# Expert FFN stage moved from 256-token to 512-token tiles, with its buffers, PSUM banks and waits laid out anew

A Trainium2 kernel in raw Bass, reviewed for correctness before it was run.

## The reference

~~~python
import numpy as np
import jax
import jax.numpy as jnp
def _softmax(x, axis=-1):
    return jax.nn.softmax(x, axis=axis)
def _gelu(x):
    return jax.nn.gelu(x, approximate=True)
def _silu(x):
    return jax.nn.silu(x)
def _sigmoid(x):
    return jax.nn.sigmoid(x)
def _layernorm(x, axis=-1, eps=1e-05):
    m = jnp.mean(x, axis=axis, keepdims=True)
    v = jnp.var(x, axis=axis, keepdims=True)
    return (x - m) / jnp.sqrt(v + eps)
def _scatter_add(tgt, idx, src, axis=0):
    return tgt.at[idx].add(src)
def _segment_sum(src, seg, n):
    return jax.ops.segment_sum(src, seg, n)
kernel_name = 'mk_gnn_ffn_d1_gnn_r8_99539a'
def setup_inputs(seed: int=0):
    np.random.seed(seed)
    _w = jnp.asarray
    def _rec_inputs():
        import jax
        import jax.numpy as jnp
        _gk = jax.random.key(seed)
        x = -0.0002117 + 1 * jax.random.normal(jax.random.fold_in(_gk, 1), (12500, 256), jnp.float32)
        src = jax.random.randint(jax.random.fold_in(_gk, 2), (200000,), 0, 12500, jnp.int32)
        dst = jax.random.randint(jax.random.fold_in(_gk, 3), (200000,), 0, 12500, jnp.int32)
        _o = jnp.argsort(dst, stable=True)
        src = src[_o]
        dst = dst[_o]
        return (x, src, dst)
    x, src, dst = _rec_inputs()
    def _L0_gnn_setup():
        import jax, jax.numpy as jnp
        import numpy as np
        N_NODES = 12500
        N_EDGES = 400000
        IN_FEATS = 256
        OUT_FEATS = 256
        key = jax.random.key(seed)
        k1, k2, k3, k4 = jax.random.split(key, 4)
        x = jax.random.normal(k1, (N_NODES, IN_FEATS), dtype=jnp.float32)
        edge_index = jax.random.randint(k2, (2, N_EDGES), 0, N_NODES, dtype=jnp.int64)
        bound = 1.0 / np.sqrt(2 * IN_FEATS)
        W = jax.random.uniform(k3, (OUT_FEATS, 2 * IN_FEATS), minval=-bound, maxval=bound, dtype=jnp.float32)
        b = jax.random.uniform(k4, (OUT_FEATS,), minval=-bound, maxval=bound, dtype=jnp.float32)
        return {'x': x, 'edge_index': edge_index, 'W': W, 'b': b}
    _L0_gnn_all = _L0_gnn_setup()
    _L0_gnn_in = {k: v for k, v in _L0_gnn_all.items() if k in ('W', 'b')}
    del _L0_gnn_all
    def _L0_ffn_setup():
        import jax, jax.numpy as jnp
        import numpy as np
        NUM_EXPERTS = 8
        TOP_K = 2
        B, S, D = (8, 1024, 256)
        def _moe(tokens, router_w, w1, b1, w2, b2):
            N = tokens.shape[0]
            E = router_w.shape[0]
            logits = tokens.astype(jnp.float32) @ router_w.astype(jnp.float32).T
            probs = jax.nn.softmax(logits, axis=-1)
            rw, re = jax.lax.top_k(probs, TOP_K)
            if TOP_K > 1:
                rw = rw / jnp.maximum(rw.sum(-1, keepdims=True), 1e-12)
            rw = rw.astype(tokens.dtype)
            combine = jnp.zeros((N, E), tokens.dtype).at[jnp.arange(N)[:, None], re].set(rw)
            out = tokens
            for e in range(E):
                h = jax.nn.gelu(tokens @ w1[e] + b1[e], approximate=False)
                y = h @ w2[e] + b2[e]
                out = out + combine[:, e:e + 1] * y
            return out
        key = jax.random.key(seed)
        ks = jax.random.split(key, 4)
        scale = 1.0 / np.sqrt(D).astype(np.float32)
        return {'input_embeddings': jax.random.normal(ks[0], (B, S, D), jnp.float32), 'router_w': jax.random.normal(ks[1], (NUM_EXPERTS, D), jnp.float32) * scale, 'w1': jax.random.normal(ks[2], (NUM_EXPERTS, D, D), jnp.float32) * scale, 'b1': jnp.zeros((NUM_EXPERTS, D), jnp.float32), 'w2': jax.random.normal(ks[3], (NUM_EXPERTS, D, D), jnp.float32) * scale, 'b2': jnp.zeros((NUM_EXPERTS, D), jnp.float32)}
    _L0_ffn_all = _L0_ffn_setup()
    _L0_ffn_in = {k: v for k, v in _L0_ffn_all.items() if k in ('router_w', 'w1', 'b1', 'w2', 'b2')}
    del _L0_ffn_all
    return {'x': x, 'src': src, 'dst': dst, 'L0_gnn_W': _L0_gnn_in['W'], 'L0_gnn_b': _L0_gnn_in['b'], 'L0_ffn_router_w': _L0_ffn_in['router_w'], 'L0_ffn_w1': _L0_ffn_in['w1'], 'L0_ffn_b1': _L0_ffn_in['b1'], 'L0_ffn_w2': _L0_ffn_in['w2'], 'L0_ffn_b2': _L0_ffn_in['b2']}
def reference(x, src, dst, L0_gnn_W, L0_gnn_b, L0_ffn_router_w, L0_ffn_w1, L0_ffn_b1, L0_ffn_w2, L0_ffn_b2):
    import jax
    import jax.numpy as jnp
    def _L0_gnn_ref(x, edge_index, W, b):
        import jax, jax.numpy as jnp
        import numpy as np
        N_NODES = 12500
        N_EDGES = 400000
        IN_FEATS = 256
        OUT_FEATS = 256
        dst, src = (edge_index[0], edge_index[1])
        agg = jnp.zeros_like(x).at[dst].set(x[src])
        h = jnp.concatenate((x, agg), axis=-1)
        return h @ W.T + b
    def _L0_ffn_ref(input_embeddings, router_w, w1, b1, w2, b2):
        import jax, jax.numpy as jnp
        import numpy as np
        NUM_EXPERTS = 8
        TOP_K = 2
        B, S, D = (8, 1024, 256)
        def _moe(tokens, router_w, w1, b1, w2, b2):
            N = tokens.shape[0]
            E = router_w.shape[0]
            logits = tokens.astype(jnp.float32) @ router_w.astype(jnp.float32).T
            probs = jax.nn.softmax(logits, axis=-1)
            rw, re = jax.lax.top_k(probs, TOP_K)
            if TOP_K > 1:
                rw = rw / jnp.maximum(rw.sum(-1, keepdims=True), 1e-12)
            rw = rw.astype(tokens.dtype)
            combine = jnp.zeros((N, E), tokens.dtype).at[jnp.arange(N)[:, None], re].set(rw)
            out = tokens
            for e in range(E):
                h = jax.nn.gelu(tokens @ w1[e] + b1[e], approximate=False)
                y = h @ w2[e] + b2[e]
                out = out + combine[:, e:e + 1] * y
            return out
        b, s, d = input_embeddings.shape
        tokens = input_embeddings.reshape(b * s, d)
        return _moe(tokens, router_w, w1, b1, w2, b2).reshape(b, s, d)
    edge_index = jnp.stack([src, dst])
    x = x + _L0_gnn_ref(_layernorm(x, axis=-1), edge_index, L0_gnn_W, L0_gnn_b)
    x = x + _L0_ffn_ref(_layernorm(x, axis=-1)[None], L0_ffn_router_w, L0_ffn_w1, L0_ffn_b1, L0_ffn_w2, L0_ffn_b2)[0]
    return x
_drawn_inputs = setup_inputs
def setup_inputs(seed=0):
    import zlib
    import numpy as np
    out = dict(_drawn_inputs(seed))
    spreads = {'L0_ffn_b1': (0.0, 0.349), 'L0_ffn_b2': (0.0, 0.1)}
    factors = {}
    for name, (base, spread) in spreads.items():
        noise = np.random.default_rng([zlib.crc32(name.encode()), seed]).standard_normal(out[name].shape)
        drawn = base * np.exp(spread * noise) if base else spread * noise
        out[name] = jnp.asarray(drawn.astype(out[name].dtype))
    for name, factor in factors.items():
        out[name] = (out[name] * factor).astype(out[name].dtype)
    return out
~~~

## The kernel before

This version passed the check below.

Parts that the change does not touch are left out, as marked.

~~~python
import concourse.bass as bass
from concourse import mybir
from concourse.alu_op_type import AluOpType as ALU
from contextlib import ExitStack
P = 128
N = 12500
D = 256
E = 8
EDGES = 200000
T = (N + P - 1) // P
TAIL = N - (T - 1) * P
NP = T * P
CH = 125
NCH = EDGES // CH
GC = 32
NG = NCH // GC
BITS = 7
EXP0 = 16
POW0 = 4 * 6
GA = 6
H1, H2 = 4, 25
TP = H1 * H2
assert TP >= T
KEY = 16384
B = 7
NB = T // B
XT = 256
RB = 14
R = 1 << RB
assert R >= NP + XT
NT = (2 * NP + E * (XT - 1)) // XT + 1
DUMMY = NT - 2 * NP // XT
ROWS = E * R + DUMMY * XT
SCALE = 64.0
EPS = 1e-5
class Count:
    def __init__(self, eng, sem):
        self.eng, self.sem, self.base, self.n = eng, sem, 0, 0
    def start(self, base):
        self.base, self.n = base, 0
    def done(self, instruction):
        instruction.then_inc(self.sem, 1)
        self.n += 1
    def settle(self):
        self.eng.wait_ge(self.sem, self.base + self.n)
def gnn_moe(nc, x, src_cols, edge_rows, wg, bg, rw, w1, b1, w2, b2, out):
    f32, f16, bf16, i32, u16, u8 = (mybir.dt.float32, mybir.dt.float16, mybir.dt.bfloat16, mybir.dt.int32, mybir.dt.uint16,
                               mybir.dt.uint8)
    ACT = mybir.ActivationFunctionType
    AX = mybir.AxisListType
    ds = bass.ds
    SIZE = {f32: 4, i32: 4, f16: 2, bf16: 2, u16: 2}
    agg_rows = nc.dram_tensor("agg_rows", [NP + P, D], f32).ap()
    tok_rows = nc.dram_tensor("tok_rows", [ROWS, 2 * D], f16).ap()
    y_rows = nc.dram_tensor("y_rows", [NT * XT, D], f32).ap()
    ctx = ExitStack()
    with ctx:
        def sb(name, shape, dt):
            return ctx.enter_context(nc.sbuf_tensor(name, shape, dt))
        def sem(name):
            return ctx.enter_context(nc.semaphore(name))
        xs = sb("xs", [P, T, D], f32)
        w1s = sb("w1s", [P, 2, E, 2, D], f16)
        w2s = sb("w2s", [P, 2, E, 2, D], f16)
        wgs = sb("wgs", [P, 2, 2, 2 * D], f16)
        rws = sb("rws", [P, 2, E], f32)
        b1s = sb("b1s", [P, E, 2], f32)
        bgs = sb("bgs", [P, D], f32)
        ident = sb("ident", [P, P], f32)
        identh = sb("identh", [P, P], f16)
        mv = sb("mv", [P, T, 2], f32)
        rstd = sb("rstd", [P, T], f32)
# ... lines 73 to 83 left out
        comb = sb("comb", [P, 2, T], f32)
        cnt = sb("cnt", [P, E], f32)
        tab = sb("tab", [P, 2, NT], i32)
        x32 = sb("x32", [P, 2, D], f32)
        pow2 = sb("pow2", [P, NG], i32)
        kcode = sb("kcode", [P, CH], f32)[:, :]
        tri = sb("tri", [P, P], bf16)[:, :]
        ones = sb("ones", [P, P], bf16)[:, :]
        rank = sb("rank", [P, E], f32)[:, :]
        eoff = sb("eoff", [P, E], f32)[:, :]
        zero8 = sb("zero8", [P, E], f32)[:, :]
        msk = sb("msk", [P, B + 1, E], bf16)[:, :, :]
        zt = sb("zt", [P, 2, 2 * D], f16)
        zrow = sb("zrow", [P, E], i32)
        nt8 = sb("nt8", [P, E], i32)[:, :]
        ntf = sb("ntf", [P, E], f32)[:, :]
        cend = sb("cend", [P, E], f32)[:, :]
        jidx = sb("jidx", [P, NT], f32)[:, :]
        tej = sb("tej", [P, NT], f32)[:, :]
        tst = sb("tst", [P, NT], f32)[:, :]
        start = sb("start", [P, E], f32)[:, :]
        yidx = sb("yidx", [P, 2, 2, B], i32)
        arena_bytes = 60000
        arena = sb("arena", [P, arena_bytes], u8)
        class Arena:
            def __init__(self):
                self.at = 0
            def take(self, shape, dt):
# ... lines 112 to 115 left out
                self.at += (n + 31) // 32 * 32
                assert self.at <= arena_bytes, self.at
                names = "abcd"[:len(shape) - 1]
                if len(names) > 1:
# ... lines 120 to 143 left out
        wst = one.take([P, 2, D], f32)
        onesh = one.take([P, P], f16)
        brow = one.take([P, D], f16)
        bpart = xn[0:1, :, :].rearrange("p a d -> p (a d)").bitcast(f16)[:, 0:3 * D].rearrange("p (n d) -> p n d", d=D)
        brest = pb[0:1, 0, :]
        two = Arena()
# ... lines 150 to 158 left out
        pg = three.take([P, 2, B, D], f32)
        thl = three.take([P, 2, B, 2 * D], f16)
        t32 = three.take([P, B, D], f32)
        tT = three.take([P, 2, D], f32)
        lg = three.take([P, B, E], f32)
        lex = three.take([P, B, E], f32)
        pr = three.take([P, B, E], f32)
        tmp = three.take([P, B, E], f32)
        oh1 = three.take([P, B, E], f32)
        oh2 = three.take([P, B, E], f32)
        pos = three.take([P, B, E], f32)
        r7 = three.take([P, 8, B], f32)
        sidx = three.take([P, 2, 2, B], i32)
        pidx = three.take([P, 2, B], i32)
        four = Arena()
        xd = four.take([P, 2, 2, 2 * D], f16)
        xT = four.take([P, 2, 2, 2, XT], f16)
        h32 = four.take([P, 2, 2, XT], f32)
        hh = four.take([P, 2, 2, XT], f16)
        hl = four.take([P, 2, 2, XT], f16)
        yb = four.take([P, 2, 2, D], f32)
        four.at = (max(three.at, four.at) + 31) // 32 * 32
        tge = four.take([P, NT, E], f32)
        which = four.take([P, 2 * T], i32)
        whichf = four.take([P, 2 * T], f32)
        chosen = four.take([P, 2 * T, E], f32)
        b2s = four.take([P, E, D], f32)
        five = Arena()
        yg = five.take([P, 2, 2, B, D], f32)
        bank = [ctx.enter_context(nc.psum_tensor(f"bank{i}", [P, 512], f32)) for i in range(8)]
        s_src, s_small, s_wg = sem("s_src"), sem("s_small"), sem("s_wg")
        s_x = [sem(f"s_x{i}") for i in range(NB // 2)]
        s_wst = [sem("s_wst0"), sem("s_wst1")]
# ... lines 192 to 216 left out
        scattered = [sem("scattered0"), sem("scattered1")]
        zrow_ready, zeros_stored, dummies_stored = sem("zrow_ready"), sem("zeros_stored"), sem("dummies_stored")
        tab_ready, zt_ready = sem("tab_ready"), sem("zt_ready")
        xd_full = [sem("xd_full0"), sem("xd_full1")]
        xt4_ready, xt4_hi, xt4_lo, h_ready, gelu_ready, hh_ready, hl_ready, y_ready, y_taken = (
            sem(n) for n in ("xt4_ready", "xt4_hi", "xt4_lo", "h_ready", "gelu_ready", "hh_ready", "hl_ready",
                             "y_ready", "y_taken"))
        y_stored = [sem("y_stored0"), sem("y_stored1")]
        experts_done, yidx_ready = sem("experts_done"), sem("yidx_ready")
# ... lines 226 to 232 left out
        def _(sp):
            sp.dma_start(srcs, src_cols).then_inc(s_src, 16)
            sp.dma_start(bgs[:, :], bg.rearrange("(a d) -> a d", a=1).broadcast_to([P, D])).then_inc(s_small, 16)
            sp.dma_start(rws[:, :, :].rearrange("p a e -> p (a e)"), rw).then_inc(s_small, 16)
            sp.dma_start(b1s[:, :, :].rearrange("p a e -> p (a e)"), b1).then_inc(s_small, 16)
            sp.dma_start(wgf, wg).then_inc(s_wg, 16)
            for c in range(len(s_x)):
                n = x_chunk if c < len(s_x) - 1 else x_chunk - 1
                sp.dma_start(xs[:, c * x_chunk:c * x_chunk + n, :], tokens(x, c * x_chunk, n)).then_inc(s_x[c], 16)
            sp.wait_ge(zeroed, 1)
            sp.dma_start(xs[0:TAIL, T - 1, :], x[(T - 1) * P:N, :]).then_inc(s_x[-1], 16)
            sp.wait_ge(s_small, 48)
            sp.dma_start(agg_rows[NP:NP + P, :], bgs[:, :]).then_inc(s_brow, 16)
            sp.wait_ge(zt_ready, 1)
            for j in range(DUMMY):
                sp.dma_start(tok_rows[E * R + j * XT:E * R + (j + 1) * XT, :].rearrange("(h p) d -> p h d", p=P),
                             zt[:, :, :]).then_inc(dummies_stored, 16)
            sp.wait_ge(brow_zeroed, 1)
            sp.wait_ge(bparts_ready, 1)
            for n in range(3):
                sp.dma_start(brow[n:n + 1, :], bpart[:, n, :]).then_inc(s_brows, 16)
            def load_weight(w, e, c):
                sp.dma_start(wst[:, c, :], w[ds(e, 1), c * P:(c + 1) * P, :].rearrange("e k f -> k (e f)")
                             ).then_inc(s_wst[c], 16)
            def store_agg(i):
                for k in range(2):
                    sp.wait_ge(agg_copied, 2 * i + k + 1)
                    sp.dma_start(agg_rows[ds((2 * i + k) * P, P), :], pb[:, k, :]).then_inc(agg_stored[k], 16)
            def store_and_load(i, c, w, e):
# ... lines 262 to 274 left out
            with sp.Fori(4 * E - 2, T // 2) as i:
                store_agg(i)
            sp.wait_ge(zrow_ready, 1)
            sp.dma_start(b2s.rearrange("p a e -> p (a e)"),
                         b2.rearrange("e d -> (e d)").rearrange("(a n) -> a n", a=1).broadcast_to([P, E * D])
                         ).then_inc(s_b2, 16)
            sp.wait_ge(dummies_stored, 16 * DUMMY)
            for k in range(2):
                sp.wait_ge(scattered[k], 16 * 2 * B * (NB // 2))
            for e in range(E):
                row = sp.value_load(zrow[0:1, e:e + 1], min_val=0, max_val=E * R - XT)
                sp.dma_start(tok_rows[ds(row, XT), :].rearrange("(h p) d -> p h d", p=P),
                             zt[:, :, :]).then_inc(zeros_stored, 16)
            sp.wait_ge(zeros_stored, 16 * E)
            sp.wait_ge(tab_ready, 1)
            def load_tile(j, k):
                row = sp.value_load(tab[0:1, 1, ds(j, 1)], min_val=0, max_val=ROWS - XT)
                sp.dma_start(xd[:, k, :, :],
                             tok_rows[ds(row, XT), :].rearrange("(h p) d -> p h d", p=P)).then_inc(xd_full[k], 16)
            def store_tile(j, k):
                sp.wait_ge(y_taken, j + 1)
                sp.dma_start(y_rows[ds(j * XT, XT), :].rearrange("(h p) d -> p h d", p=P),
                             yb[:, k, :, :]).then_inc(y_stored[k], 16)
            for j in range(2):
                load_tile(j, j)
            for j in range(2):
                sp.wait_ge(xt4_ready, j + 1)
                load_tile(j + 2, j)
            with sp.Fori(0, NT // 2 - 2) as i:
                for k in range(2):
                    sp.wait_ge(xt4_ready, 2 * i + k + 3)
                    load_tile(2 * i + k + 4, k)
                    store_tile(2 * i + k, k)
            for j in range(NT - 4, NT):
                store_tile(j, j % 2)
            for k in range(2):
                sp.wait_ge(y_stored[k], 16 * (NT // 2))
            sp.sem_inc(experts_done, 1)
            with sp.Fori(0, NB - 1) as b:
# ... lines 314 to 320 left out
        def _(pool):
# ... lines 322 to 325 left out
            for j in range(GC):
                gp.memset(weigh[:, j // 2, :, j % 2], 2.0 ** (BITS * j + EXP0 - 127)).then_inc(iota_ready, 1)
            gp.memset(zt[:, :, :], 0.0).then_inc(zt_ready, 1)
            gp.memset(onesh, 1.0).then_inc(consts_ready, 1)
            did.done(gp.iota(pow2[:, :].bitcast(f32), [[1, NG]], POW0 // 4, 0, allow_small_or_imprecise_dtypes=True))
# ... lines 331 to 337 left out
            did.settle()
            gp.tensor_scalar(pow2[:, :], pow2[:, :].bitcast(f32), float(4 << 23), None, ALU.mult).then_inc(consts_ready, 1)
            for m in (ident, identh):
                gp.affine_select(out=m[:, :], in_=m[:, :], compare_op=ALU.not_equal, fill=1.0, base=0,
# ... lines 342 to 358 left out
            def add_self(i):
                for k in range(2):
                    pool.wait_ge(self_copied, 2 * i + k + 1)
                    xt_ = xs[:, ds(2 * i + k, 1), :].rearrange("p a d -> p (a d)")
                    gp.tensor_tensor(xt_, xt_, sf[:, k, :], ALU.add).then_inc(self_added, 1)
            gp.iota(kcode, [[KEY, CH]], KEY, 0, allow_small_or_imprecise_dtypes=True).then_inc(consts3_ready, 1)
            did.done(gp.memset(tri, 1.0))
# ... lines 366 to 407 left out
            def scatter_tokens(b, k):
                pool.wait_ge(sidx_ready, b + 1)
                pool.sem_inc(turn, 1)
                for s in range(B):
                    for r in range(2):
                        gp.indirect_dma_start(tok_rows, bass.IndirectOffsetOnAxis(sidx[:, k, r, s:s + 1], 0),
                                              thl[:, k, s, :], None).then_inc(scattered[k], 16)
            gather_agg(0, 0)
            gather_agg(1, 1)
# ... lines 417 to 435 left out
        def _(act):
            sc = nc.scalar
            def scale_group(g):
                act.wait_ge(last_taken, g + 1)
                v = vbuf[:, ds(g, 1), :].rearrange("p a t -> p (a t)")
                sc.activation(v.bitcast(bf16), v, ACT.Copy, scale=pow2[:, ds(g, 1)].bitcast(f32)).then_inc(scaled, 1)
            SA = GA - 2
            act.wait_ge(iota_ready, 2 + GC)
# ... lines 444 to 447 left out
            act.wait_ge(iota_ready, 2 + GC)
            sc.activation(rstd[:, :], mv[:, :, 1], ACT.Sqrt, bias=eps[:, :]).then_inc(std_ready, 1)
            act.wait_ge(ln_ready, 1)
            act.wait_ge(s_brows, 48)
            def normalise(i):
                for k in range(2):
                    t = 2 * i + k
                    sc.activation(xn[:, k, :], xs[:, ds(t, 1), :].rearrange("p a d -> p (a d)"), ACT.Identity,
                                  bias=nmr[:, ds(t, 1)], scale=rstd[:, ds(t, 1)]).then_inc(xn_ready, 1)
            def take_transposed(i, first):
                for k in range(2):
                    act.wait_ge(xt_ready, 2 * i + k + 1)
                    sc.activation(xh[:, k, :], bank[k][:, 0:D], ACT.Copy).then_inc(xh_ready, 1)
                    if not first:
                        act.wait_ge(xl_ready, 2 * i + k - 1)
                    sc.activation(x32[:, k, :], bank[k][:, 0:D], ACT.Copy).then_inc(x32_ready, 1)
            def take_products(i, k, first):
                act.wait_ge(g_ready, 2 * i + k + 1)
                if not first:
                    act.wait_ge(agg_stored[k], 16 * i)
                sc.activation(pb[:, k, :], bank[5 + k][:, 0:D], ACT.Copy, scale=1.0 / SCALE).then_inc(agg_copied, 1)
                if not first:
                    act.wait_ge(self_added, 2 * i + k - 1)
                sc.activation(sf[:, k, :], bank[2 + k][:, 0:D], ACT.Copy, scale=1.0 / SCALE).then_inc(self_copied, 1)
            def pair_step(i, first, ahead, group):
                take_products(i, 0, first)
# ... lines 474 to 490 left out
            def deviations(b):
                act.wait_ge(var_ready, b + 2)
                sc.activation(rstd[:, ds(b * B, B)], mv[:, ds(b * B, B), 1], ACT.Sqrt,
                              bias=eps[:, :]).then_inc(std_ready, 1)
            def tokens_of(b):
                act.wait_ge(ln_ready, b + 2)
                for s in range(B):
                    t = b * B + s
                    sc.activation(t32[:, s, :], xs[:, ds(t, 1), :].rearrange("p a d -> p (a d)"), ACT.Identity,
                                  bias=nmr[:, ds(t, 1)], scale=rstd[:, ds(t, 1)]).then_inc(t_ready, 1)
                for s in range(B):
                    act.wait_ge(tt_ready, b * B + s + 1)
                    sc.activation(tT[:, s % 2, :], bank[s % 2][:, 0:D], ACT.Copy).then_inc(ttc_ready, 1)
            def exponentials(b):
                act.wait_ge(ldiff_ready, b + 1)
                sc.activation(lex, lg, ACT.Exp).then_inc(lexp_ready, 1)
            deviations(0)
            tokens_of(0)
            with act.Fori(0, NB - 1) as b:
                deviations(b + 1)
                exponentials(b)
                tokens_of(b + 1)
            exponentials(NB - 1)
            act.wait_ge(tab_ready, 1)
            def take_tokens(j, k, first):
                act.wait_ge(xt4_ready, j + 1)
                if not first:
                    act.wait_ge(h_ready, j - 1)
                sc.activation(xT[:, k, 0, :, :].rearrange("p a b -> p (a b)"),
                              bank[k][:, :].bitcast(f16)[:, 0:2 * XT], ACT.Copy).then_inc(xt4_hi, 1)
            def hidden(j, k, first):
                e = act.value_load(tab[0:1, 0, ds(j, 1)], min_val=0, max_val=E - 1)
                act.wait_ge(h_ready, j + 1)
                if not first:
                    act.wait_ge(hl_ready, j - 1)
                for c in range(2):
                    last = sc.activation(h32[:, k, c, :], bank[2 + k][:, c * XT:(c + 1) * XT], ACT.Gelu,
                                         bias=b1s[:, ds(e, 1), c], scale=1.0 / SCALE)
                last.then_inc(gelu_ready, 1)
            def step_of_two(i, first):
                for k in range(2):
                    take_tokens(2 * i + k + 2, k, False)
                    hidden(2 * i + k + 1, 1 - k, first and k == 0)
            take_tokens(0, 0, True)
            take_tokens(1, 1, True)
            hidden(0, 0, True)
            step_of_two(0, True)
            with act.Fori(1, NT // 2 - 1) as i:
                step_of_two(i, False)
            hidden(NT - 1, 1, False)
        @block.tensor
        def _(pe):
            mm = nc.tensor.matmul
            pe.wait_ge(consts_ready, 7)
            def group_of_chunks(g, k, first):
# ... lines 546 to 548 left out
                for c in range(GC):
                    last = mm(bank[4][:, 0:TP], oh_lo[:, k, c // 2, :, c % 2], oh_hi[:, c // 2, :, c % 2],
                              start=(c == 0), stop=(c == GC - 1))
                last.then_inc(onehots_used, 1)
            def node_linear(i, k, first):
                pe.wait_ge(xh_ready, 2 * i + k + 1)
# ... lines 555 to 559 left out
                for c in range(2):
                    for a, w in ((xh, 0), (xh, 1), (xl, 0)):
# ... lines 562 to 564 left out
                        n += 1
                mm(bank[5 + k][:, 0:D], onesh, brow, start=False, stop=True).then_inc(g_ready, 1)
            def node_transposes(i, first):
                for k in range(2):
# ... lines 569 to 571 left out
                    for c in range(2):
                        last = nc.tensor.transpose(bank[k][:, c * P:(c + 1) * P], xn[:, k, c * P:(c + 1) * P],
                                                   ident[:, :])
                    last.then_inc(xt_ready, 1)
            def pair_step(i, first):
                node_transposes(i + 1, False)
# ... lines 578 to 596 left out
            def logits(b, first):
                for s in range(B + 1):
                    if s < B:
# ... lines 600 to 602 left out
                        for c in range(2):
                            last = nc.tensor.transpose(bank[s % 2][:, c * P:(c + 1) * P],
                                                       t32[:, s, c * P:(c + 1) * P], ident[:, :])
                        last.then_inc(tt_ready, 1)
                    if s >= 1:
                        q = s - 1
                        pe.wait_ge(ttc_ready, b * B + q + 1)
                        for c in range(2):
                            last = mm(bank[2][:, q * E:(q + 1) * E], tT[:, q % 2, c * P:(c + 1) * P], rws[:, c, :],
                                      start=(c == 0), stop=(c == 1))
                last.then_inc(lg_ready, 1)
            def places_of(b):
                pe.wait_ge(msk_ready, b + 1)
                places = bank[3][:, 0:(B + 1) * E]
                mm(places, tri, msk.rearrange("p a e -> p (a e)"), start=True, stop=False)
                for s in range(B):
                    n = B - s
                    last = mm(bank[3][:, (s + 1) * E:(B + 1) * E].rearrange("p (a e) -> p a e", e=E), ones,
                              msk[:, s:s + 1, :].broadcast_to([P, n, E]), start=False, stop=(s == B - 1))
                last.then_inc(pos_ready, 1)
            logits(0, True)
            with pe.Fori(0, NB - 1) as b:
                places_of(b)
                logits(b + 1, False)
            places_of(NB - 1)
            pe.wait_ge(tab_ready, 1)
            pe.wait_ge(w_prep, 4 * E)
            def tile_in(i, k, j, first):
                pe.wait_ge(xd_full[k], 16 * i + 16)
                if not first:
                    pe.wait_ge(xt4_hi, j - 1)
                    pe.wait_ge(xt4_lo, j - 1)
                for w in range(2):
                    flip = bank[k + 6 * w][:, :].bitcast(f16)
                    for c in range(2):
                        for h in range(2):
                            at = c * XT + h * P
                            last = nc.tensor.transpose(flip[:, at:at + P],
                                                       xd[:, k, h, w * D + c * P:w * D + (c + 1) * P], identh[:, :])
                last.then_inc(xt4_ready, 1)
            def expert_of(j):
                return pe.value_load(tab[0:1, 0, ds(j, 1)], min_val=0, max_val=E - 1)
            def tile_hidden(j, k, e, first):
                pe.wait_ge(xt4_hi, j + 1)
                pe.wait_ge(xt4_lo, j + 1)
                if not first:
                    pe.wait_ge(gelu_ready, j - 1)
                for f in range(2):
                    n = 0
                    for c in range(2):
                        for w, a in ((0, 0), (0, 1), (1, 0)):
                            last = mm(bank[2 + k][:, f * XT:(f + 1) * XT],
                                      w1s[:, w, ds(e, 1), c, f * P:(f + 1) * P].rearrange("p a f -> p (a f)"),
                                      xT[:, k, a, c, :], start=(n == 0), stop=(n == 5))
                            n += 1
                last.then_inc(h_ready, 1)
            def tile_out(j, k, e, first):
                pe.wait_ge(hh_ready, j + 1)
                pe.wait_ge(hl_ready, j + 1)
                if not first:
                    pe.wait_ge(y_taken, j - 1)
                n = 0
                for c in range(2):
                    for a, w in ((hh, 0), (hl, 0), (hh, 1)):
                        for h in range(2):
                            last = mm(bank[4 + k][:, h * D:(h + 1) * D], a[:, k, c, h * P:(h + 1) * P],
                                      w2s[:, w, ds(e, 1), c, :].rearrange("p a d -> p (a d)"),
                                      start=(n == 0 and h == 0), stop=(n == 5 and h == 1))
                        n += 1
                last.then_inc(y_ready, 1)
            def step_of_two(i, first):
                e = [expert_of(2 * i), expert_of(2 * i + 1), expert_of(2 * i + 2)]
                for k in range(2):
                    j = 2 * i + k
                    tile_in(i + 1, k, j + 2, False)
                    tile_hidden(j + 1, 1 - k, e[k + 1], first and k == 0)
                    tile_out(j, k, e[k], first)
            tile_in(0, 0, 0, True)
            tile_in(0, 1, 1, True)
            tile_hidden(0, 0, expert_of(0), True)
            step_of_two(0, True)
            with pe.Fori(1, NT // 2 - 1) as i:
                step_of_two(i, False)
            e = [expert_of(NT - 2), expert_of(NT - 1)]
            tile_hidden(NT - 1, 1, e[1], False)
            tile_out(NT - 2, 0, e[0], False)
            tile_out(NT - 1, 1, e[1], False)
        @block.vector
        def _(dve):
            ve = nc.vector
            did = Count(dve, vec_done)
# ... lines 694 to 696 left out
            dve.wait_ge(s_src, 16)
            step(ve.tensor_scalar(part, srcs, P - 1, None, ALU.bitwise_and))
            step(ve.tensor_copy(lo7, part))
            step(ve.tensor_scalar(srcs, srcs, 7, None, ALU.logical_shift_right))
            step(ve.tensor_scalar(part, srcs, 41.0, None, ALU.mult))
            step(ve.tensor_scalar(part, part, 10, None, ALU.logical_shift_right))
            did.done(ve.tensor_copy(hi1, part))
            did.done(ve.scalar_tensor_tensor(hi2, part, -float(H2), srcs, ALU.mult, ALU.add))
            dve.wait_ge(s_small, 48)
            step(ve.tensor_scalar(brest, bgs[0:1, :], SCALE, None, ALU.mult))
            for n in range(3):
                step(ve.tensor_copy(bpart[:, n, :], brest))
# ... lines 709 to 737 left out
            def high_onehots(g, first):
# ... lines 739 to 749 left out
                for a in range(H1):
                    last = ve.tensor_tensor(oh_hi[:, :, a * H2:(a + 1) * H2, :], oh_2,
                                            oh_1[:, :, a:a + 1, :].broadcast_to([CH, GC // 2, H2, 2]), ALU.mult)
                last.then_inc(onehots_ready, 1)
            def take_group(g):
                dve.wait_ge(onehots_used, g + 1)
                sums = bank[4][:, 0:T].bitcast(u16).rearrange("p (t h) -> p t h", h=2)
                ve.tensor_scalar(vbuf[:, ds(g, 1), :].rearrange("p a t -> p (a t)"), sums[:, :, 1], 7, None,
                                  ALU.logical_shift_right).then_inc(last_taken, 1)
            def group(g, k, first, base):
                did.start(base)
# ... lines 761 to 778 left out
            did.settle()
            ve.scalar_tensor_tensor(nmr[:, :], mv[:, :, 0], -1.0, rstd[:, :], ALU.mult, ALU.mult).then_inc(ln_ready, 1)
            before += 1
            with dve.Fori(GA // 2, NG // 2) as i:
# ... lines 783 to 850 left out
            def normaliser(b):
                dve.wait_ge(std_ready, b + 2)
                rb, nb = rstd[:, ds(b * B, B)], nmr[:, ds(b * B, B)]
                step(ve.reciprocal(rb, rb))
                ve.scalar_tensor_tensor(nb, mv[:, ds(b * B, B), 0], -1.0, rb, ALU.mult, ALU.mult).then_inc(ln_ready, 1)
            def split_tokens(b, k, i, first):
                dve.wait_ge(t_ready, b * B + B)
# ... lines 858 to 865 left out
            def token_batch(b, k, i, first, more, ahead):
# ... lines 867 to 908 left out
                for r, v in ((0, c1), (1, c2)):
                    did.done(ve.tensor_copy(sidx[:, k, r, :], v))
                    did.done(ve.tensor_copy(slots[:, r, ds(b * B, B)], v))
                did.done(ve.tensor_tensor(base8[:, :], base8[:, :], bank[3][:, B * E:(B + 1) * E], ALU.add))
                did.settle()
                dve.sem_inc(sidx_ready, 1)
# ... lines 915 to 926 left out
                for k in range(2):
                    did.start(start3 + (2 * i + k) * PER3)
                    token_batch(2 * i + k, k, i, False, True, True)
            did.start(start3 + (NB - 4) * PER3)
            token_batch(NB - 4, 0, NB // 2 - 2, False, True, True)
            token_batch(NB - 3, 1, NB // 2 - 2, False, True, False)
            token_batch(NB - 2, 0, NB // 2 - 1, False, True, False)
            token_batch(NB - 1, 1, NB // 2 - 1, False, False, False)
            step(ve.tensor_copy(zrow[:, :], base8[:, :]))
            dve.sem_inc(zrow_ready, 1)
            step(ve.tensor_tensor(cnt[:, :], base8[:, :], eoff, ALU.subtract))
            step(ve.tensor_scalar(nt8, cnt[:, :], float(XT - 1), None, ALU.add))
            step(ve.tensor_scalar(nt8, nt8, 8, None, ALU.logical_shift_right))
            step(ve.tensor_copy(ntf, nt8))
            step(ve.tensor_tensor_scan(cend, ntf, zero8, 0.0, ALU.add, ALU.add))
            step(ve.tensor_copy(cnt[:, :], cend))
            step(ve.tensor_copy(base8[:, :], ntf))
            step(ve.tensor_tensor_scan(jidx, one8[:, :].broadcast_to([P, NT]), zcol[:, :].broadcast_to([P, NT]), -1.0, ALU.add,
                                       ALU.add))
            step(ve.tensor_tensor(tge, cnt[:, :].unsqueeze(1).broadcast_to([P, NT, E]),
                                  jidx.unsqueeze(2).broadcast_to([P, NT, E]), ALU.is_le))
            step(ve.tensor_reduce(tej, tge, AX.X, ALU.add))
            step(ve.tensor_tensor(tge, tge, base8[:, :].unsqueeze(1).broadcast_to([P, NT, E]), ALU.mult))
            step(ve.tensor_reduce(tst, tge, AX.X, ALU.add))
            step(ve.tensor_tensor(tst, jidx, tst, ALU.subtract))
            step(ve.tensor_scalar(tst, tst, float(XT), None, ALU.mult))
            step(ve.scalar_tensor_tensor(tab[:, 1, :], tej, float(R), tst, ALU.mult, ALU.add))
            step(ve.tensor_scalar(tab[:, 0, :], tej, float(E - 1), None, ALU.min))
            dve.sem_inc(tab_ready, 1)
            step(ve.tensor_tensor(start, cnt[:, :], base8[:, :], ALU.subtract))
            step(ve.tensor_scalar(start, start, float(XT), None, ALU.mult))
            row = slots[:, :, :].rearrange("p r t -> p (r t)")
            step(ve.tensor_scalar(which, row, RB, None, ALU.logical_shift_right))
            step(ve.tensor_scalar(whichf, which, -1.0, float(E), ALU.mult, ALU.add))
            step(ve.tensor_scalar(row, row, R - 1, None, ALU.bitwise_and))
            step(ve.tensor_tensor(chosen, whichf.unsqueeze(2).broadcast_to([P, 2 * T, E]),
                                  rank.unsqueeze(1).broadcast_to([P, 2 * T, E]), ALU.is_equal))
            step(ve.tensor_tensor(chosen, chosen, start.unsqueeze(1).broadcast_to([P, 2 * T, E]), ALU.mult))
            step(ve.tensor_reduce(whichf, chosen, AX.X, ALU.add))
            step(ve.tensor_tensor(row, row, whichf, ALU.add))
            end4 = did.base + did.n
            def take_tokens(j, k, first):
                dve.wait_ge(xt4_ready, j + 1)
                if not first:
                    dve.wait_ge(h_ready, j - 1)
                ve.tensor_copy(xT[:, k, 1, :, :].rearrange("p a b -> p (a b)"),
                               bank[6 + k][:, :].bitcast(f16)[:, 0:2 * XT]).then_inc(xt4_lo, 1)
            def split_hidden(j, k, first):
                dve.wait_ge(gelu_ready, j + 1)
                if not first:
                    dve.wait_ge(y_ready, j - 1)
                ve.tensor_copy(hh[:, k, :, :], h32[:, k, :, :]).then_inc(hh_ready, 1)
                dve.wait_ge(hh_ready, j + 1)
                ve.tensor_tensor(hl[:, k, :, :], h32[:, k, :, :], hh[:, k, :, :], ALU.subtract).then_inc(hl_ready, 1)
            def take_results(i, j, k, first):
                e = dve.value_load(tab[0:1, 0, ds(j, 1)], min_val=0, max_val=E - 1)
                dve.wait_ge(y_ready, j + 1)
                if not first:
                    dve.wait_ge(y_stored[k], 16 * i)
                bias = b2s[:, ds(e, 1), :].broadcast_to([P, 2, D])
                ve.scalar_tensor_tensor(yb[:, k, :, :], bank[4 + k][:, :].rearrange("p (h d) -> p h d", h=2),
                                        1.0 / SCALE, bias, ALU.mult, ALU.add).then_inc(y_taken, 1)
            def step_of_two(i, first):
                for k in range(2):
                    j = 2 * i + k
                    take_tokens(j + 2, k, False)
                    split_hidden(j + 1, 1 - k, first and k == 0)
                    take_results(i, j, k, first)
            take_tokens(0, 0, True)
            take_tokens(1, 1, True)
            split_hidden(0, 0, True)
            dve.wait_ge(s_b2, 16)
            step_of_two(0, True)
            with dve.Fori(1, NT // 2 - 1) as i:
                step_of_two(i, False)
            split_hidden(NT - 1, 1, False)
            take_results(NT // 2 - 1, NT - 2, 0, False)
            take_results(NT // 2 - 1, NT - 1, 1, False)
            def give_slots(b, k, base):
                did.start(base)
# ... lines 1007 to 1009 left out
            def result_batch(b, k, i, ahead, base):
                did.start(base)
                dve.wait_ge(yg_full[k], 16 * 2 * B * i + 16 * 2 * B)
                for r in range(2):
                    for s in range(B):
                        t = b * B + s
                        xt_ = xs[:, ds(t, 1), :].rearrange("p a d -> p (a d)")
                        did.done(ve.scalar_tensor_tensor(xt_, yg[:, k, r, s, :], comb[:, r, ds(t, 1)], xt_, ALU.mult,
                                                         ALU.add))
                    did.settle()
                dve.sem_inc(out_ready, 1)
# ... lines 1021 to 1030 left out
def kernel(x, src, dst, L0_gnn_W, L0_gnn_b, L0_ffn_router_w, L0_ffn_w1, L0_ffn_b1, L0_ffn_w2, L0_ffn_b2):
# ... lines 1032 to 1051 left out
    args = [nc.dram_tensor(k, v.shape, mb.dt.from_np(v.dtype), kind="ExternalInput").ap() for k, v in arrays.items()]
    out = nc.dram_tensor("out", (N, D), mb.dt.float32, kind="ExternalOutput").ap()
# ... lines 1054 to 1056 left out
~~~

## The change

The expert stage now handles 512 tokens per tile, so each weight load of the hidden products serves twice as many columns and the tile count falls from 106 to 56. A hidden half now fills a whole PSUM bank. The eight banks are therefore divided into one pair for transposes, two pairs for hidden products and one pair for expert outputs. The transposes and outputs become single-buffered with tighter waits, while SBUF tiles stay double-buffered. The zero source shrinks to one row group that is broadcast into the padding stores.

~~~diff
--- before.py
+++ after.py
@@ -23,13 +23,15 @@
 assert TP >= T
 KEY = 16384
 B = 7
 NB = T // B
-XT = 256
+XT = 512
+XB = XT // P
 RB = 14
 R = 1 << RB
 assert R >= NP + XT
-NT = (2 * NP + E * (XT - 1)) // XT + 1
+NT = (2 * NP + E * (XT - 1)) // XT
+assert NT % 2 == 0
 DUMMY = NT - 2 * NP // XT
 ROWS = E * R + DUMMY * XT
 SCALE = 64.0
 EPS = 1e-5
@@ -92,9 +94,9 @@
         rank = sb("rank", [P, E], f32)[:, :]
         eoff = sb("eoff", [P, E], f32)[:, :]
         zero8 = sb("zero8", [P, E], f32)[:, :]
         msk = sb("msk", [P, B + 1, E], bf16)[:, :, :]
-        zt = sb("zt", [P, 2, 2 * D], f16)
+        zt = sb("zt", [P, 1, 2 * D], f16)
         zrow = sb("zrow", [P, E], i32)
         nt8 = sb("nt8", [P, E], i32)[:, :]
         ntf = sb("ntf", [P, E], f32)[:, :]
         cend = sb("cend", [P, E], f32)[:, :]
@@ -170,14 +172,14 @@
         r7 = three.take([P, 8, B], f32)
         sidx = three.take([P, 2, 2, B], i32)
         pidx = three.take([P, 2, B], i32)
         four = Arena()
-        xd = four.take([P, 2, 2, 2 * D], f16)
+        xd = four.take([P, 2, XB, 2 * D], f16)
         xT = four.take([P, 2, 2, 2, XT], f16)
         h32 = four.take([P, 2, 2, XT], f32)
         hh = four.take([P, 2, 2, XT], f16)
         hl = four.take([P, 2, 2, XT], f16)
-        yb = four.take([P, 2, 2, D], f32)
+        yb = four.take([P, 2, XB, D], f32)
         four.at = (max(three.at, four.at) + 31) // 32 * 32
         tge = four.take([P, NT, E], f32)
         which = four.take([P, 2 * T], i32)
         whichf = four.take([P, 2 * T], f32)
@@ -245,9 +247,9 @@
             sp.dma_start(agg_rows[NP:NP + P, :], bgs[:, :]).then_inc(s_brow, 16)
             sp.wait_ge(zt_ready, 1)
             for j in range(DUMMY):
                 sp.dma_start(tok_rows[E * R + j * XT:E * R + (j + 1) * XT, :].rearrange("(h p) d -> p h d", p=P),
-                             zt[:, :, :]).then_inc(dummies_stored, 16)
+                             zt[:, :, :].broadcast_to([P, XB, 2 * D])).then_inc(dummies_stored, 16)
             sp.wait_ge(brow_zeroed, 1)
             sp.wait_ge(bparts_ready, 1)
             for n in range(3):
                 sp.dma_start(brow[n:n + 1, :], bpart[:, n, :]).then_inc(s_brows, 16)
@@ -283,9 +285,9 @@
                 sp.wait_ge(scattered[k], 16 * 2 * B * (NB // 2))
             for e in range(E):
                 row = sp.value_load(zrow[0:1, e:e + 1], min_val=0, max_val=E * R - XT)
                 sp.dma_start(tok_rows[ds(row, XT), :].rearrange("(h p) d -> p h d", p=P),
-                             zt[:, :, :]).then_inc(zeros_stored, 16)
+                             zt[:, :, :].broadcast_to([P, XB, 2 * D])).then_inc(zeros_stored, 16)
             sp.wait_ge(zeros_stored, 16 * E)
             sp.wait_ge(tab_ready, 1)
             def load_tile(j, k):
                 row = sp.value_load(tab[0:1, 1, ds(j, 1)], min_val=0, max_val=ROWS - XT)
@@ -516,16 +518,16 @@
                 act.wait_ge(xt4_ready, j + 1)
                 if not first:
                     act.wait_ge(h_ready, j - 1)
                 sc.activation(xT[:, k, 0, :, :].rearrange("p a b -> p (a b)"),
-                              bank[k][:, :].bitcast(f16)[:, 0:2 * XT], ACT.Copy).then_inc(xt4_hi, 1)
+                              bank[0][:, :].bitcast(f16)[:, 0:2 * XT], ACT.Copy).then_inc(xt4_hi, 1)
             def hidden(j, k, first):
                 e = act.value_load(tab[0:1, 0, ds(j, 1)], min_val=0, max_val=E - 1)
                 act.wait_ge(h_ready, j + 1)
                 if not first:
                     act.wait_ge(hl_ready, j - 1)
                 for c in range(2):
-                    last = sc.activation(h32[:, k, c, :], bank[2 + k][:, c * XT:(c + 1) * XT], ACT.Gelu,
+                    last = sc.activation(h32[:, k, c, :], bank[2 + 2 * k + c][:, :], ACT.Gelu,
                                          bias=b1s[:, ds(e, 1), c], scale=1.0 / SCALE)
                 last.then_inc(gelu_ready, 1)
             def step_of_two(i, first):
                 for k in range(2):
@@ -629,14 +631,14 @@
             pe.wait_ge(w_prep, 4 * E)
             def tile_in(i, k, j, first):
                 pe.wait_ge(xd_full[k], 16 * i + 16)
                 if not first:
-                    pe.wait_ge(xt4_hi, j - 1)
-                    pe.wait_ge(xt4_lo, j - 1)
+                    pe.wait_ge(xt4_hi, j)
+                    pe.wait_ge(xt4_lo, j)
                 for w in range(2):
-                    flip = bank[k + 6 * w][:, :].bitcast(f16)
+                    flip = bank[w][:, :].bitcast(f16)
                     for c in range(2):
-                        for h in range(2):
+                        for h in range(XB):
                             at = c * XT + h * P
                             last = nc.tensor.transpose(flip[:, at:at + P],
                                                        xd[:, k, h, w * D + c * P:w * D + (c + 1) * P], identh[:, :])
                 last.then_inc(xt4_ready, 1)
@@ -650,25 +652,25 @@
                 for f in range(2):
                     n = 0
                     for c in range(2):
                         for w, a in ((0, 0), (0, 1), (1, 0)):
-                            last = mm(bank[2 + k][:, f * XT:(f + 1) * XT],
+                            last = mm(bank[2 + 2 * k + f][:, :],
                                       w1s[:, w, ds(e, 1), c, f * P:(f + 1) * P].rearrange("p a f -> p (a f)"),
                                       xT[:, k, a, c, :], start=(n == 0), stop=(n == 5))
                             n += 1
                 last.then_inc(h_ready, 1)
             def tile_out(j, k, e, first):
                 pe.wait_ge(hh_ready, j + 1)
                 pe.wait_ge(hl_ready, j + 1)
                 if not first:
-                    pe.wait_ge(y_taken, j - 1)
+                    pe.wait_ge(y_taken, j)
                 n = 0
                 for c in range(2):
                     for a, w in ((hh, 0), (hl, 0), (hh, 1)):
-                        for h in range(2):
-                            last = mm(bank[4 + k][:, h * D:(h + 1) * D], a[:, k, c, h * P:(h + 1) * P],
+                        for h in range(XB):
+                            last = mm(bank[6 + h // 2][:, h % 2 * D:(h % 2 + 1) * D], a[:, k, c, h * P:(h + 1) * P],
                                       w2s[:, w, ds(e, 1), c, :].rearrange("p a d -> p (a d)"),
-                                      start=(n == 0 and h == 0), stop=(n == 5 and h == 1))
+                                      start=(n == 0 and h % 2 == 0), stop=(n == 5 and h % 2 == 1))
                         n += 1
                 last.then_inc(y_ready, 1)
             def step_of_two(i, first):
                 e = [expert_of(2 * i), expert_of(2 * i + 1), expert_of(2 * i + 2)]
@@ -677,9 +679,9 @@
                     tile_in(i + 1, k, j + 2, False)
                     tile_hidden(j + 1, 1 - k, e[k + 1], first and k == 0)
                     tile_out(j, k, e[k], first)
             tile_in(0, 0, 0, True)
-            tile_in(0, 1, 1, True)
+            tile_in(0, 1, 1, False)
             tile_hidden(0, 0, expert_of(0), True)
             step_of_two(0, True)
             with pe.Fori(1, NT // 2 - 1) as i:
                 step_of_two(i, False)
@@ -935,9 +937,9 @@
             step(ve.tensor_copy(zrow[:, :], base8[:, :]))
             dve.sem_inc(zrow_ready, 1)
             step(ve.tensor_tensor(cnt[:, :], base8[:, :], eoff, ALU.subtract))
             step(ve.tensor_scalar(nt8, cnt[:, :], float(XT - 1), None, ALU.add))
-            step(ve.tensor_scalar(nt8, nt8, 8, None, ALU.logical_shift_right))
+            step(ve.tensor_scalar(nt8, nt8, XT.bit_length() - 1, None, ALU.logical_shift_right))
             step(ve.tensor_copy(ntf, nt8))
             step(ve.tensor_tensor_scan(cend, ntf, zero8, 0.0, ALU.add, ALU.add))
             step(ve.tensor_copy(cnt[:, :], cend))
             step(ve.tensor_copy(base8[:, :], ntf))
@@ -969,9 +971,9 @@
                 dve.wait_ge(xt4_ready, j + 1)
                 if not first:
                     dve.wait_ge(h_ready, j - 1)
                 ve.tensor_copy(xT[:, k, 1, :, :].rearrange("p a b -> p (a b)"),
-                               bank[6 + k][:, :].bitcast(f16)[:, 0:2 * XT]).then_inc(xt4_lo, 1)
+                               bank[1][:, :].bitcast(f16)[:, 0:2 * XT]).then_inc(xt4_lo, 1)
             def split_hidden(j, k, first):
                 dve.wait_ge(gelu_ready, j + 1)
                 if not first:
                     dve.wait_ge(y_ready, j - 1)
@@ -983,10 +985,13 @@
                 dve.wait_ge(y_ready, j + 1)
                 if not first:
                     dve.wait_ge(y_stored[k], 16 * i)
                 bias = b2s[:, ds(e, 1), :].broadcast_to([P, 2, D])
-                ve.scalar_tensor_tensor(yb[:, k, :, :], bank[4 + k][:, :].rearrange("p (h d) -> p h d", h=2),
-                                        1.0 / SCALE, bias, ALU.mult, ALU.add).then_inc(y_taken, 1)
+                for h in range(XB // 2):
+                    last = ve.scalar_tensor_tensor(yb[:, k, 2 * h:2 * h + 2, :],
+                                                   bank[6 + h][:, :].rearrange("p (h d) -> p h d", h=2),
+                                                   1.0 / SCALE, bias, ALU.mult, ALU.add)
+                last.then_inc(y_taken, 1)
             def step_of_two(i, first):
                 for k in range(2):
                     j = 2 * i + k
                     take_tokens(j + 2, k, False)
~~~

## The check

The check is the build for the chip, then a run in the instruction-level simulator with its race detector on. The run must end, and the outputs must be finite and agree with the reference within bounds. The ways it can end:

A. it passes
B. a data race: two accesses to the same memory (SBUF, PSUM or DRAM) that nothing orders, a PSUM bank conflict among them
C. a semaphore race: a wait that different increments can meet, or an increment or clear that is not ordered with a wait and can change what the wait sees
D. deadlock or hang: instructions wait on each other for ever, whether the build finds the cycle, the simulator stops, or the run times out
E. NaN or inf turns up in an output or on the way
F. wrong values: finite, but they differ from the reference by more than the check allows
G. a read of memory that was never written or still holds another tile's data, or an access out of bounds
H. the build refuses the kernel: no space, an operand or instruction that the hardware rules do not allow, or a check of the builder such as low-precision accumulation
I. the chip stops the program with an error

## The review, before the run

**Sizes.** `NT = (25088 + 8*511)//512 = 56`, which is even and equals the largest possible sum of per-expert ceilings. At least 49 tiles are real, so at most 7 are dummies, and `DUMMY = 56 - 49 = 7`. The highest dummy row is 131072 + 6·512 = 134144 = `ROWS - XT`. The shift becomes 9. Safe.

**Padding.** Each expert gets 512 zero rows after its last token. `R - NP` is 3840, so these rows do not reach the next expert. The stride-0 source of `zt[:, :, :].broadcast_to([P, XB, 2 * D])` is only read. Safe.

**Arena.** `xd`..`yb` take 40960 bytes. The visible takes of `three` sum to 39872. The rest of `four` adds 1792+800+800+6272+8192, ending at 58816 of 60000.

The larger tiles now also cover `t32`, `tT`, the logits scratch and `sidx`. Their last readers are ordered through `tab_ready`, or through the `scattered` waits, then `xd_full`, then `xt4_ready`. Safe.

**Shapes.** `bank[w]` as f16 holds exactly 2·512 elements. A hidden matmul writes 512 fp32 columns, one whole bank, which is the limit the Trainium skill's tensor-engine page gives. Safe.

In `tile_out`, `start` falls on the first matmul of each bank (h=0 and h=2 at n=0). The second half of each bank finds its bits clear and overwrites. Safe.

**Banks 0 and 1 (transposes, single-buffered).** PE writes, ACT reads bank 0 and DVE reads bank 1. `tile_in` now waits `xt4_hi >= j` and `xt4_lo >= j`, so tile j-1 has been copied out. The prologue call became `tile_in(0, 1, 1, False)`, so tile 1 waits too. Safe.

**Banks 2..5 (hidden, double-buffered by k).** Tile j waits `gelu_ready >= j-1`, which releases tile j-2. Tiles 0 and 1 use different pairs, so `first and k == 0` is right there. Safe.

**Banks 6 and 7 (outputs, now single-buffered).** PE writes them in `tile_out` and DVE reads them in `take_results`. The wait became `pe.wait_ge(y_taken, j)`, but it sits under `if not first`. The caller is still `tile_out(j, k, e[k], first)`, and `step_of_two(0, True)` passes `True` for both k=0 and k=1.

So tile 1 skips the wait. That was harmless when tile 1 owned bank 5 and tile 0 bank 4. Now both write banks 6 and 7.

Could another wait order the two? Before `tile_out(1)`, PE has waited for these counts:
- `xt4_hi >= 3` and `xt4_lo >= 3`
- `gelu_ready >= 1`
- `hh_ready >= 2` and `hl_ready >= 2`
- `xd_full[1] >= 32`

DVE's order is `take_tokens(2)`, `split_hidden(1)`, `take_results(0)`. The latest DVE event PE has seen is the `hl_ready` of `split_hidden(1)`, just before the read of banks 6 and 7. SP's load of tile 3 waits only for `xt4_ready >= 2`, and SP first looks at `y_taken` later, in `store_tile(0)`. ACT sees nothing of `y_taken`.

So the DVE read of tile 0's outputs and PE's `start=True` write of tile 1 are unordered. `hl_ready = 2` releases both sides: DVE goes on to the read, and PE may pass its last wait. PE's transposes and 12 hidden matmuls come in between, but they give only a time margin. The skill's PSUM page says the chip does not arbitrate two engines on one bank and quadrant; it raises a collision error.

Later trips pass `False` and wait `y_taken >= j`, and the epilogue does too. Only tile 1 is exposed. The call needed `first and k == 0`.

**Deadlock.** In step j, PE needs `y_taken >= j`, given by `take_results(j-1)`. That needs `y_ready >= j` and `gelu_ready >= j+1`, both of which follow from PE's step j-1. SP loads tiles up to 55 in 26 trips, and each `y_stored` reaches 16·28. No cycle.

**yb.** Two DVE instructions fill it and the second signals. This in-order pattern already appears in `high_onehots`. Safe.

**Numerics.** The products and their order are unchanged. In the simulator, wrong values could arise only from the overwritten tile 0 outputs.

The least trustworthy place is `tile_out(j, k, e[k], first)` in the first `step_of_two`.

A 6%, B 85%, C 1%, D 1%, E 1%, F 3%, G 1%, H 1%, I 1%.

Forecast: B

## The result

The version failed with a data race.

~~~text
PsumBankConflict: PSUM bank conflict (core 0): PE WRITE(bank6) and the earlier DVE READ(bank6) both use PSUM bank 6, partitions 0-31, and nothing orders them: the earlier instruction is DVE instruction #1603 and engine PE is only synchronized with DVE instructions through #1602. Two engines may not access one 2048-byte PSUM bank within the same 32-partition quadrant at the same time, reads included and whether or not their bytes overlap (here partitions 0-127 on DVE and 0-127 on PE): the bank is one single-ported RAM per partition and the hardware does not arbitrate. On trn2 the NEFF runs to completion and NRT reports TRAINIUM_NC_ERROR_TYPE_PSUM_COLLISION (NRT_EXEC_COMPLETED_WITH_ERR, code 1004), a colliding read can return corrupted data and a colliding Activation or DVE write is mostly dropped; measured for every pairing of a PE write, an Activation read or write and a DVE read or write in one block, clean across quadrants and across banks. Order the two with a semaphore wait, or put them on different banks. (neuron-cc's scheduler fences such pairs, in a pass concourse does not run; Tile serializes the accesses to each PSUM bank.)
Prior Instruction I-5508 : DVE TensorScalarPtr out=[dt.float32@arena_set+8192:[[15000, 128], [1, 512]]] in=[dt.float32@bank6_set:[[512, 128], [1, 512]], 0.015625, dt.float32@arena_set:R[DVE_tmp_5515][[15000, 128], [0, 2], [1, 256]]] op0=AluOpType.mult reverse0=False op1=AluOpType.add reverse1=False apply_transpose=False is_tensor_scalar_addr=False is_scalar_tensor_tensor=True is_tensor_tensor_scan=False negate_second_output=False 
Current Instruction I-3096 :  PE Matmult out=[dt.float32@bank6_set:[[512, 128], [1, 256]]] in=[dt.float16@w2s_set:R[PE_tmp_3094][[8192, 128], [1, 256]], dt.float16@arena_set+13312:[[30000, 128], [1, 128]]] start_tensor_calc=True stop_tensor_calc=False tile_size=(128, 128) tile_position=(0, 0) 
~~~

## The repair

A later version passed the same check. Against the failing version:

~~~diff
--- before.py
+++ after.py
@@ -672,19 +672,19 @@
                                       start=(n == 0 and h % 2 == 0), stop=(n == 5 and h % 2 == 1))
                         n += 1
                 last.then_inc(y_ready, 1)
             def step_of_two(i, first):
                 e = [expert_of(2 * i), expert_of(2 * i + 1), expert_of(2 * i + 2)]
                 for k in range(2):
                     j = 2 * i + k
                     tile_in(i + 1, k, j + 2, False)
                     tile_hidden(j + 1, 1 - k, e[k + 1], first and k == 0)
-                    tile_out(j, k, e[k], first)
+                    tile_out(j, k, e[k], first and k == 0)
             tile_in(0, 0, 0, True)
             tile_in(0, 1, 1, False)
             tile_hidden(0, 0, expert_of(0), True)
             step_of_two(0, True)
             with pe.Fori(1, NT // 2 - 1) as i:
                 step_of_two(i, False)
             e = [expert_of(NT - 2), expert_of(NT - 1)]
             tile_hidden(NT - 1, 1, e[1], False)
             tile_out(NT - 2, 0, e[0], False)
~~~

## Why

The change put the expert outputs of both tile parities in one pair of banks. Before, `tile_out` wrote `bank[4 + k]`, so tile 0 owned bank 4 and tile 1 owned bank 5. After, it writes `bank[6 + h // 2]` whatever k is, and `take_results` reads `bank[6 + h]`. The wait was tightened to match, `pe.wait_ge(y_taken, j)`, but it stayed under `if not first:`.

The caller kept `tile_out(j, k, e[k], first)`. The prologue runs `step_of_two(0, True)`, so `first` is True for k=0 and for k=1. Tile 0 has no earlier tile's outputs to wait for. Tile 1 now has a predecessor in banks 6 and 7 and still skips the wait.

No other wait covers the gap. Up to the first matmul of `tile_out` for tile 1, PE has waited for `xt4_hi` and `xt4_lo` at 3, `gelu_ready` at 1, and `hh_ready` and `hl_ready` at 2. In `step_of_two(0, True)` DVE runs `take_results` for tile 0 after `split_hidden` for tile 1, whose subtract raises `hl_ready` to 2. That is the latest DVE event PE knows of. The bank reads come after it, and PE has not waited for `y_taken`, the increment attached to them.

The message fits this by its addresses.
- The DVE output is `arena_set+8192`. `xd`, `xT`, `h32`, `hh` and `hl` take 8192+8192+8192+4096+4096 = 32768 bytes, which is 8192 floats. So this is `yb` at k=0, h=0.
- The PE operand is `arena_set+13312` in f16. `hh` starts at byte 24576, which is element 12288, and one k is 1024 elements. So this is `hh` at k=1, with `start_tensor_calc=True`: the first matmul of `tile_out` for an odd tile.

The message gives no trip. Every other odd tile passes `False`, in `step_of_two(i, False)` and in the epilogue, and waits for `y_taken`. The only odd tile left is tile 1. PE "is only synchronized with DVE instructions through #1602", one short of the read. Instruction #1602 is not printed; the count above fits the DVE work just ahead of the read.

The repair changes one line: `tile_out(j, k, e[k], first and k == 0)`. Tile 1 now waits for `y_taken >= 1`. That increment sits on the second of the two bank reads in `take_results`, and DVE runs the two in order, so both banks have been read. Tile 0 still skips, which is right.

The wait cannot block for ever. `take_results` for tile 0 needs `y_ready >= 1`, which `tile_out` for tile 0 raises earlier in PE's own order. The repaired version passed, and nothing else differs. This is a cure and not a silencing, because it orders the overwrite after the read.

The DVE side needs no such change. There `first` guards `y_stored[k]`, and `yb` is still double-buffered by k, so skipping for both k is right.

Not settled: the tool stopped at bank 6, so the same gap on bank 7 follows from the code and is not shown by a run. The message says that nothing orders the two accesses. It does not say that they overlapped, or that any value came out wrong.

## On a chip

Yes, if timing brings the matmul and the read together: the Trainium skill's PSUM page says the hardware does not arbitrate such a pair, reports `PSUM_COLLISION` with status 1004, and mostly gives the colliding reader wrong data. If DVE were later still, tile 1's `start=True` matmuls would overwrite tile 0's outputs before they are read, which follows from the code. How often either would happen is not run.

## The review in hindsight

The review named the race, the banks, the tile and the line, and its fix, `first and k == 0`, is the repair. The deciding step was to ask, for each bank pair, whether the skip flag still matched the new reuse distance. It accepted `first and k == 0` for the hidden pairs, saw the transpose call changed to `False`, and then found `tile_out` still taking plain `first`. It then listed the counts PE had waited for in that step, instead of trusting the tightened wait.

One step is loose. "`hl_ready = 2` releases both sides" leaves out that DVE also needs `y_ready >= 1` before the read. The transposes and 12 hidden matmuls lie between tile 0's outputs and PE's last wait. They do not lie between that wait and the write. If `hl_ready` arrives last, PE goes straight from it to the write, so the time margin can vanish. The verdict does not depend on this.

## What to carry to other kernels

When a double-buffered PSUM tile becomes single-buffered, lower the reuse distance in two places: the count in the wait, and the first-trip flag that skips it. With two buffers, the first two uses have no earlier use in the loop to wait for; with one, the first alone has none. Whatever used those banks before the loop must still be ordered by some other wait. Check every caller of the guarded helper in the prologue, and list which counts the writer has really waited for before the second use. An earlier signal from the reading engine does not cover the read that follows it.
